# Node-update MLP of the edge loop reworked: residual, bias and ReLU moved between ScalarE and VectorE, node-chain steps rescheduled, and a Sqrt issued ahead of the loop

A Trainium2 kernel in raw Bass, reviewed for correctness before it was run.

## The reference

~~~python
import numpy as np
import jax
import jax.numpy as jnp
def _softmax(x, axis=-1):
    return jax.nn.softmax(x, axis=axis)
def _gelu(x):
    return jax.nn.gelu(x, approximate=True)
def _silu(x):
    return jax.nn.silu(x)
def _sigmoid(x):
    return jax.nn.sigmoid(x)
def _layernorm(x, axis=-1, eps=1e-05):
    m = jnp.mean(x, axis=axis, keepdims=True)
    v = jnp.var(x, axis=axis, keepdims=True)
    return (x - m) / jnp.sqrt(v + eps)
def _scatter_add(tgt, idx, src, axis=0):
    return tgt.at[idx].add(src)
def _segment_sum(src, seg, n):
    return jax.ops.segment_sum(src, seg, n)
kernel_name = 'mk_gnn_resnorm_d2_gnn_r8_ce1a88'
def setup_inputs(seed: int=0):
    np.random.seed(seed)
    _w = jnp.asarray
    def _rec_inputs():
        import jax
        import jax.numpy as jnp
        _gk = jax.random.key(seed)
        x = -0.0003713 + 1 * jax.random.normal(jax.random.fold_in(_gk, 1), (6250, 256), jnp.float32)
        _s = jax.random.randint(jax.random.fold_in(_gk, 2), (100000,), 0, 6250, jnp.int32)
        _d = jax.random.randint(jax.random.fold_in(_gk, 3), (100000,), 0, 6250, jnp.int32)
        _loop = jnp.arange(6250, dtype=jnp.int32)
        src = jnp.concatenate([_s, _d, _loop])
        dst = jnp.concatenate([_d, _s, _loop])
        _o = jnp.argsort(dst, stable=True)
        src = src[_o]
        dst = dst[_o]
        edge_attr_128 = -0.000128692 + 0.999872 * jax.random.normal(jax.random.fold_in(_gk, 12), (206250, 128), jnp.float32)
        edge_attr_64 = -5.3897e-05 + 0.999841 * jax.random.normal(jax.random.fold_in(_gk, 13), (206250, 64), jnp.float32)
        return (x, src, dst, edge_attr_128, edge_attr_64)
    x, src, dst, edge_attr_128, edge_attr_64 = _rec_inputs()
    def _L0_gnn_setup():
        import jax, jax.numpy as jnp
        import numpy as np
        N_NODES = 6250
        N_EDGES = 50000
        D_NODE = 256
        D_EDGE = 64
        LN_EPS = 1e-06
        def _layer_norm(x, scale, bias):
            mu = jnp.mean(x, axis=-1, keepdims=True)
            var = jnp.mean(jnp.square(x - mu), axis=-1, keepdims=True)
            return (x - mu) * jax.lax.rsqrt(var + LN_EPS) * scale + bias
        def _glorot(key, shape):
            fan_in, fan_out = shape
            std = jnp.sqrt(2.0 / (fan_in + fan_out))
            return std * jax.random.normal(key, shape, dtype=jnp.float32)
        def _relu_mlp_skip(x, Ws, bs):
            n = len(Ws)
            for i, (W, b) in enumerate(zip(Ws, bs)):
                y = x @ W + b
                if i < n - 1:
                    y = jax.nn.relu(y)
                x = x + y if y.shape[-1] == x.shape[-1] else y
            return x
        key = jax.random.key(seed)
        ks = jax.random.split(key, 10)
        inp = {'nodes': jax.random.normal(ks[0], (N_NODES, D_NODE), dtype=jnp.float32), 'edges': jax.random.normal(ks[1], (N_EDGES, D_EDGE), dtype=jnp.float32), 'senders': jax.random.randint(ks[2], (N_EDGES,), 0, N_NODES, dtype=jnp.int32), 'receivers': jax.random.randint(ks[3], (N_EDGES,), 0, N_NODES, dtype=jnp.int32), 'W_message': _glorot(ks[4], (D_NODE + D_EDGE, D_NODE)), 'mlp_W0': _glorot(ks[5], (D_NODE, D_NODE)), 'mlp_b0': jnp.zeros((D_NODE,), jnp.float32), 'mlp_W1': _glorot(ks[6], (D_NODE, D_NODE)), 'mlp_b1': jnp.zeros((D_NODE,), jnp.float32), 'mlp_W2': _glorot(ks[7], (D_NODE, D_NODE)), 'mlp_b2': jnp.zeros((D_NODE,), jnp.float32), 'ln_aggr_scale': jnp.ones((D_NODE,), jnp.float32), 'ln_aggr_bias': jnp.zeros((D_NODE,), jnp.float32), 'ln_out_scale': jnp.ones((D_NODE,), jnp.float32), 'ln_out_bias': jnp.zeros((D_NODE,), jnp.float32)}
        return inp
    _L0_gnn_all = _L0_gnn_setup()
    _L0_gnn_in = {k: v for k, v in _L0_gnn_all.items() if k in ('W_message', 'mlp_W0', 'mlp_b0', 'mlp_W1', 'mlp_b1', 'mlp_W2', 'mlp_b2', 'ln_aggr_scale', 'ln_aggr_bias', 'ln_out_scale', 'ln_out_bias')}
    del _L0_gnn_all
    def _L1_gnn_setup():
        import jax, jax.numpy as jnp
        import numpy as np
        SLOPE = 0.2
        N_NODES = 1250
        N_EDGES = 40000
        D_NODE = 256
        D_EDGE = 128
        D_HID = 256
        key = jax.random.key(seed)
        ks = jax.random.split(key, 10)
        node_features = jax.random.normal(ks[0], (N_NODES, D_NODE), dtype=jnp.float32)
        edge_features = jax.random.normal(ks[1], (N_EDGES, D_EDGE), dtype=jnp.float32)
        edge_index = jax.random.randint(ks[2], (2, N_EDGES), 0, N_NODES, dtype=jnp.int64)
        def lin(k, fan_in, fan_out):
            lim = 1.0 / np.sqrt(fan_in)
            kw, kb = jax.random.split(k)
            W = jax.random.uniform(kw, (fan_in, fan_out), minval=-lim, maxval=lim, dtype=jnp.float32)
            b = jax.random.uniform(kb, (fan_out,), minval=-lim, maxval=lim, dtype=jnp.float32)
            return (W, b)
        w_W, w_b = lin(ks[3], D_NODE, D_HID)
        ew_W, ew_b = lin(ks[4], D_EDGE, D_HID)
        a_W, a_b = lin(ks[5], 3 * D_HID, 1)
        return {'node_features': node_features, 'edge_features': edge_features, 'edge_index': edge_index, 'w_W': w_W, 'w_b': w_b, 'ew_W': ew_W, 'ew_b': ew_b, 'a_W': a_W, 'a_b': a_b}
    _L1_gnn_all = _L1_gnn_setup()
    _L1_gnn_in = {k: v for k, v in _L1_gnn_all.items() if k in ('w_W', 'w_b', 'ew_W', 'ew_b', 'a_W', 'a_b')}
    del _L1_gnn_all
    return {'x': x, 'src': src, 'dst': dst, 'edge_attr_128': edge_attr_128, 'edge_attr_64': edge_attr_64, 'L0_gnn_W_message': _L0_gnn_in['W_message'], 'L0_gnn_mlp_W0': _L0_gnn_in['mlp_W0'], 'L0_gnn_mlp_b0': _L0_gnn_in['mlp_b0'], 'L0_gnn_mlp_W1': _L0_gnn_in['mlp_W1'], 'L0_gnn_mlp_b1': _L0_gnn_in['mlp_b1'], 'L0_gnn_mlp_W2': _L0_gnn_in['mlp_W2'], 'L0_gnn_mlp_b2': _L0_gnn_in['mlp_b2'], 'L0_gnn_ln_aggr_scale': _L0_gnn_in['ln_aggr_scale'], 'L0_gnn_ln_aggr_bias': _L0_gnn_in['ln_aggr_bias'], 'L0_gnn_ln_out_scale': _L0_gnn_in['ln_out_scale'], 'L0_gnn_ln_out_bias': _L0_gnn_in['ln_out_bias'], 'L1_gnn_w_W': _L1_gnn_in['w_W'], 'L1_gnn_w_b': _L1_gnn_in['w_b'], 'L1_gnn_ew_W': _L1_gnn_in['ew_W'], 'L1_gnn_ew_b': _L1_gnn_in['ew_b'], 'L1_gnn_a_W': _L1_gnn_in['a_W'], 'L1_gnn_a_b': _L1_gnn_in['a_b']}
def reference(x, src, dst, edge_attr_128, edge_attr_64, L0_gnn_W_message, L0_gnn_mlp_W0, L0_gnn_mlp_b0, L0_gnn_mlp_W1, L0_gnn_mlp_b1, L0_gnn_mlp_W2, L0_gnn_mlp_b2, L0_gnn_ln_aggr_scale, L0_gnn_ln_aggr_bias, L0_gnn_ln_out_scale, L0_gnn_ln_out_bias, L1_gnn_w_W, L1_gnn_w_b, L1_gnn_ew_W, L1_gnn_ew_b, L1_gnn_a_W, L1_gnn_a_b):
    import jax
    import jax.numpy as jnp
    def _L0_gnn_ref(nodes, edges, senders, receivers, W_message, mlp_W0, mlp_b0, mlp_W1, mlp_b1, mlp_W2, mlp_b2, ln_aggr_scale, ln_aggr_bias, ln_out_scale, ln_out_bias):
        import jax, jax.numpy as jnp
        import numpy as np
        N_NODES = 6250
        N_EDGES = 50000
        D_NODE = 256
        D_EDGE = 64
        LN_EPS = 1e-06
        def _layer_norm(x, scale, bias):
            mu = jnp.mean(x, axis=-1, keepdims=True)
            var = jnp.mean(jnp.square(x - mu), axis=-1, keepdims=True)
            return (x - mu) * jax.lax.rsqrt(var + LN_EPS) * scale + bias
        def _glorot(key, shape):
            fan_in, fan_out = shape
            std = jnp.sqrt(2.0 / (fan_in + fan_out))
            return std * jax.random.normal(key, shape, dtype=jnp.float32)
        def _relu_mlp_skip(x, Ws, bs):
            n = len(Ws)
            for i, (W, b) in enumerate(zip(Ws, bs)):
                y = x @ W + b
                if i < n - 1:
                    y = jax.nn.relu(y)
                x = x + y if y.shape[-1] == x.shape[-1] else y
            return x
        total_nodes = nodes.shape[0]
        sender_features = nodes[senders]
        msg_in = jnp.concatenate([sender_features, edges], axis=-1)
        messages = msg_in @ W_message
        agg = jax.ops.segment_sum(messages, receivers, num_segments=total_nodes)
        h = _layer_norm(jax.nn.relu(agg) + nodes, ln_aggr_scale, ln_aggr_bias)
        nodes_out = _relu_mlp_skip(h, [mlp_W0, mlp_W1, mlp_W2], [mlp_b0, mlp_b1, mlp_b2])
        nodes_new = _layer_norm(nodes + nodes_out, ln_out_scale, ln_out_bias)
        return nodes_new
    def _L1_gnn_ref(node_features, edge_features, edge_index, w_W, w_b, ew_W, ew_b, a_W, a_b):
        import jax, jax.numpy as jnp
        import numpy as np
        SLOPE = 0.2
        N_NODES = 1250
        N_EDGES = 40000
        D_NODE = 256
        D_EDGE = 128
        D_HID = 256
        N = node_features.shape[0]
        lrelu = lambda x: jax.nn.leaky_relu(x, negative_slope=SLOPE)
        h = lrelu(node_features @ w_W + w_b)
        edge_h = lrelu(edge_features @ ew_W + ew_b)
        tgt = edge_index[0]
        nbr = edge_index[1]
        h_i = h[tgt]
        h_j = h[nbr]
        e_ij = jnp.concatenate([h_i, h_j, edge_h], axis=-1) @ a_W + a_b
        seg_max = jax.ops.segment_max(e_ij, tgt, num_segments=N)
        ex = jnp.exp(e_ij - seg_max[tgt])
        seg_sum = jax.ops.segment_sum(ex, tgt, num_segments=N)
        alpha = ex / seg_sum[tgt]
        msg = alpha * h_j
        out = jax.ops.segment_sum(msg, tgt, num_segments=N)
        return lrelu(out)
    edge_index = jnp.stack([src, dst])
    x = _layernorm(x + _L0_gnn_ref(x, edge_attr_64, src, dst, L0_gnn_W_message, L0_gnn_mlp_W0, L0_gnn_mlp_b0, L0_gnn_mlp_W1, L0_gnn_mlp_b1, L0_gnn_mlp_W2, L0_gnn_mlp_b2, L0_gnn_ln_aggr_scale, L0_gnn_ln_aggr_bias, L0_gnn_ln_out_scale, L0_gnn_ln_out_bias), axis=-1)
    x = _layernorm(x + _L1_gnn_ref(x, edge_attr_128, edge_index, L1_gnn_w_W, L1_gnn_w_b, L1_gnn_ew_W, L1_gnn_ew_b, L1_gnn_a_W, L1_gnn_a_b), axis=-1)
    return x
_drawn_inputs = setup_inputs
def setup_inputs(seed=0):
    import zlib
    import numpy as np
    out = dict(_drawn_inputs(seed))
    spreads = {'L0_gnn_mlp_b0': (0.0, 0.276),
     'L0_gnn_mlp_b1': (0.0, 0.342),
     'L0_gnn_mlp_b2': (0.0, 0.336),
     'L0_gnn_ln_aggr_scale': (1.0, 0.2),
     'L0_gnn_ln_aggr_bias': (0.0, 0.1),
     'L0_gnn_ln_out_scale': (1.0, 0.2),
     'L0_gnn_ln_out_bias': (0.0, 0.1)}
    factors = {'edge_attr_128': 6.929, 'L1_gnn_ew_W': 7.481, 'L1_gnn_ew_b': 37.354, 'L1_gnn_a_W': 5.187}
    for name, (base, spread) in spreads.items():
        noise = np.random.default_rng([zlib.crc32(name.encode()), seed]).standard_normal(out[name].shape)
        drawn = base * np.exp(spread * noise) if base else spread * noise
        out[name] = jnp.asarray(drawn.astype(out[name].dtype))
    for name, factor in factors.items():
        out[name] = (out[name] * factor).astype(out[name].dtype)
    return out
~~~

## The kernel before

This version passed the check below.

Parts that the change does not touch are left out, as marked.

~~~python
from contextlib import ExitStack
import concourse.bass as bass
from concourse import mybir
ALU = mybir.AluOpType
ACT = mybir.ActivationFunctionType
F32 = mybir.dt.float32
BF16 = mybir.dt.bfloat16
I32 = mybir.dt.int32
U32 = mybir.dt.uint32
U16 = mybir.dt.uint16
AX = mybir.AxisListType
P = 128
GC = 7
TURN = 4
L = 16
U = 2
TILES = L * U
EB = 4
SUMS = (5, 5, 5, 4, 4, 4, 4, 4)
HR = 4
SA = sum(SUMS)
NB_SUMS = len(SUMS)
SLOPE = 0.2
LN_EPS = 1e-6
RES_EPS = 1e-5
MASKED = -1e38
WHOLE = 12582912.0
LOWEST = -1e37
# ... lines 29 to 37 left out
def build(nc, a, n_nodes, n_edges):
    z = sizes(n_nodes, n_edges)
    NT, NB, GP, RT, EP, NPM, NCH = (z[n] for n in ("tiles", "blocks", "gp", "rec_tiles", "passes", "most_passes", "chunks"))
    USED, NTA = z["used"], z["sum_tiles"]
    NH = NB + 1
    D = a["x"].shape[1]
    DE0 = a["edge64"].shape[2]
    W0 = D + DE0
    KC = D // P
    HW = D + 2
    NS = NT // L
    NGC = RT // GC
    RC = -(-(RT + P) // P)
    SPAN = RC * P * P
    DUMP = RT * P
    FAR = 4096.0
    DST = 1 << (NB * P - 1).bit_length()
    NBP = NB + NB % 2
    N2 = 2 * NBP
    assert N2 <= P
    nodetab = nc.dram_tensor("nodetab", [NH * P, HW], F32, kind="Internal").ap()
    x1_rows = nc.dram_tensor("x1_rows", [NH * P, D], F32, kind="Internal").ap()
    recs = nc.dram_tensor("recs", [2 * SPAN, 1], F32, kind="Internal").ap()
    with ExitStack() as top:
        def sb(name, shape, dt=F32, ctx=top):
            return ctx.enter_context(nc.sbuf_tensor(name, shape, dt))
        def sem(name, ctx=top):
            return ctx.enter_context(nc.semaphore(name))
# ... lines 66 to 71 left out
        def stage_sem(name):
            return nc.alloc_semaphore(name=name)
        pairs = [top.enter_context(nc.psum_tensor(f"bank{i}", [P, 1024], F32)) for i in range(4)]
# ... lines 75 to 120 left out
        with ExitStack() as ctx:
# ... lines 122 to 187 left out
            PACK = 512 // NB
            PIECES = [(n, c, min(512, NPM - c)) for n in range(2) for c in range(0, NPM, 512)]
# ... lines 190 to 201 left out
            def _(pool):
                nc.gpsimd.iota(iota_i[:], pattern=[[1, P]], base=0, channel_multiplier=0).then_inc(iota_done, 1)
                nc.gpsimd.iota(lane_i[:], pattern=[[1, 1]], base=0, channel_multiplier=1).then_inc(iota_done, 1)
                nc.gpsimd.iota(gnum_i[:], pattern=[[1, GP]], base=0, channel_multiplier=GP).then_inc(iota_done, 1)
                nc.gpsimd.iota(gnum_ci[:], pattern=[[1, max(NGC, NPM)]], base=0, channel_multiplier=0).then_inc(iota_done, 1)
                pool.wait_ge(cand_ready, 1)
                nc.gpsimd.partition_all_reduce(best[:].rearrange("p a b -> p (a b)"), cand[:].rearrange("p a b -> p (a b)"),
                                               P, bass.bass_isa.ReduceOp.max).then_inc(best_ready, 1)
            @block.tensor
            def _(pe):
# ... lines 212 to 235 left out
            def _(dve):
# ... lines 237 to 284 left out
                link(v.tensor_tensor(ge[:], le[:], over_blocks(gmax[:]), ALU.mult))
                link(v.tensor_reduce(cand[:, 1, :], ge[:], AX.X, ALU.max))
                v.memset(lo[:], 0.0).then_inc(cand_ready, 1)
                link(v.tensor_copy(dst_f[:], dst_i[:, 0:NTA]))
# ... lines 289 to 303 left out
                link(v.tensor_tensor(cnt[:, 0:NB], best[:, 0, :], lo[:], ALU.subtract))
                link(v.tensor_scalar(cnt[:, 0:NB], cnt[:, 0:NB], 1.0, None, ALU.max))
                wide = [P, NB, NCH]
                link(v.tensor_tensor(over_j[:], cnt[:, 0:NB].unsqueeze(2).to_broadcast(wide), steps[:].unsqueeze(1).to_broadcast(wide),
# ... lines 308 to 310 left out
                link(v.tensor_copy(last_col[:], cum[:, NB - 1:NB]))
                link(v.tensor_scalar(passes[:], last_col[:], float(EP), None, ALU.max))
                link(v.tensor_tensor(first[:, 0:NB], cum[:, 0:NB], cnt[:, 0:NB], ALU.subtract))
                link(v.memset(begin[:], float(NTA)))
# ... lines 315 to 325 left out
                for j, (n, c, many) in enumerate(PIECES):
                    dve.wait_ge(tables_ready, j + 1)
                    out = block_f[:, c + 1:c + 1 + many] if n == 0 else jumps_p[:, c:c + many]
                    v.tensor_copy(out, banks[4 + j % 4][:, 0:many]).then_inc(tables_kept, 1)
                dve.wait_ge(tables_kept, len(PIECES))
# ... lines 331 to 367 left out
                link(v.tensor_copy(at_all[:, 0:U], dump[:].to_broadcast([P, U])))
                link(v.tensor_reduce(most[:], cnt_bc[:], AX.X, ALU.max))
                link(v.tensor_scalar(most[:], most[:], float(P - 1), None, ALU.add))
                link(v.tensor_copy(q_end[:], most[:]))
                link(v.tensor_scalar(q_end[:], q_end[:], 7, None, ALU.logical_shift_right))
                link(v.tensor_scalar(most[:], q_end[:], 1.0, None, ALU.max))
                link(v.memset(has[:], 0.0))
                link(v.tensor_tensor_scan(q_cum[:], most[:], has[:], 0.0, ALU.add, ALU.add))
# ... lines 376 to 384 left out
                link(v.tensor_scalar(turns_i[:], turns_i[:], TURN.bit_length() - 1, None, ALU.logical_shift_right))
                link(v.tensor_scalar(c_turns[:, 0:1], turns_i[:], 2, None, ALU.max))
                link(v.tensor_scalar(c_turns[:, 1:2], c_turns[:, 0:1], 1, None, ALU.subtract))
                link(v.tensor_copy(c_block[:], banks[2][:, 0:NGC]))
        with ExitStack() as ctx:
# ... lines 390 to 393 left out
            ab_col = sb("ab_col", [P, 1], F32, ctx)
            w_msg = sb("w_msg", [P, KC + 1, D], F32, ctx)
            w_mlp = sb("w_mlp", [P, 3, KC, D], F32, ctx)
            b_mlp = sb("b_mlp", [P, 3, KC], F32, ctx)
            w_node = sb("w_node", [P, KC, D], F32, ctx)
            rows = sb("rows", [P, SA, W0], F32, ctx)
            row["a_edge"], row["ew_b"] = rows[:, 0, 0:D], rows[:, 1, 0:D]
            hot = [sb(f"hot{u}", [P, max(SUMS), P], F32, ctx) for u in range(HR)]
            picked = [sb(f"picked{j}", [P, max(SUMS)], I32, ctx) for j in range(NB_SUMS)]
            rel = sb("rel", [P, SA], F32, ctx)
            base_cur = sb("base_cur", [P, 1], F32, ctx)
# ... lines 405 to 413 left out
            HALF = (NBP + L) // 2
# ... lines 415 to 424 left out
            sorted_bf = sb("sorted_bf", [P, 3, N2], BF16, ctx)
            r_rest = sb("r_rest", [P, TILES], F32, ctx)
            out_rows = [sb(f"out_rows{u}", [P, P], F32, ctx) for u in range(U)]
            at_now = [sb(f"at_now{u}", [P, 1], I32, ctx) for u in range(U)]
            x_blk = sb("x_blk", [P, D], F32, ctx)
            s_cur = sb("s_cur", [P, W0], F32, ctx)
            s_t = sb("s_t", [P, (KC + 1) * P], F32, ctx)
            u_n = sb("u_n", [P, D], F32, ctx)
            u2 = sb("u2", [P, D], F32, ctx)
            stats = sb("stats", [P, 6], F32, ctx)
            mv = sb("mv", [P, 2], F32, ctx)
            rstd = sb("rstd", [P, 1], F32, ctx)
            std = sb("std", [P, 1], F32, ctx)
            eps = [sb(f"eps{n}", [P, 1], F32, ctx) for n in range(3)]
            h_t = sb("h_t", [P, KC, P], F32, ctx)
            y_t = s_t[:, 0:KC * P].rearrange("p (c n) -> p c n", c=KC)
            x1_cur = u_n
            x1_t = h_t
            tab = sb("tab", [P, HW], F32, ctx)
            p_cur = sb("p_cur", [P, 1], F32, ctx)
            w_in = sem("w_in", ctx)
            consts = sem("consts", ctx)
            dve_done = sem("dve_done2", ctx)
            f_in = [sem(f"f_in{k}", ctx) for k in range(2)]
            x_in = [sem(f"x_in{j}", ctx) for j in range(NB_SUMS)]
            e_in = [sem(f"e_in{j}", ctx) for j in range(NB_SUMS)]
            o = {n: sem(n, ctx) for n in (
                "y_ready", "logit_ready", "hb_ready", "tri_ready", "tri_kept", "paired", "looked", "halved", "ranked",
                "slot_ready", "tagged_ready", "sorted", "rows_ready", "at_ready", "summed", "hot_ready",
                "picked_ready", "tot_ready", "base_ready", "rel_ready", "go_ready", "keys_ready", "folded", "packed", "turned", "parts_ready", "seeded", "primed")}
            rows_out = sem("rows_out", ctx)
            nx = {n: sem("n_" + n, ctx) for n in (
                "x", "s", "sps", "st", "agg", "h0", "h0ps", "h0t", "y0", "y1", "y2", "act0", "act1", "act2",
                "res0", "res1", "res2", "back", "x1", "x1ps", "x1t", "hid", "tab", "tab_out", "x1_out", "dve", "p", "var", "std")}
            block = ctx.enter_context(nc.Block())
            TR, ND, YT = banks[7][:, 0:(KC + 1) * P], banks[7][:, 0:D], banks[7][:, D:2 * D]
            TRI = banks[4][:, 0:N2]
            LOGITS = (banks[0], banks[1], banks[2], banks[3], banks[6])
            RING = [b for many in (5, 4, 5, 4, 5, 4, 5) for b in range(many)]
            assert len(RING) == TILES
            SINCE = [next(n for n in range(1, TILES + 1) if RING[(kk - n) % TILES] == RING[kk]) for kk in range(TILES)]
            def logits_of(kk):
                return LOGITS[RING[kk % TILES]][:, 0:D + 2]
            SORT, TURNED, S_PS = banks[4][:, 0:3 * N2], banks[4][0:N2, 3 * N2:3 * N2 + P], banks[5][:, 0:W0]
            assert 3 * N2 + P <= 512
            Y0, LOG0, SUM0 = 2 * EB, max(n - kk for kk, n in enumerate(SINCE)), NB_SUMS
            STARTS = [sum(SUMS[:j]) for j in range(NB_SUMS)]
            BATCH = [j for j, n in enumerate(SUMS) for _ in range(n)]
            FIRST, LAST = 3, 30
            SUM_AT = [FIRST + s * (LAST - FIRST + 1) // SA for s in range(SA)]
            def count_of(eng):
                return eng.value_load(passes[0:1, 0:1], min_val=EP, max_val=NPM - 1)
            def block_at(eng, p):
                return eng.value_load(block_i[:, bass.ds(p, 1)], min_val=0, max_val=NB)
            def tile_at(eng, p):
                return eng.value_load(tile_i[:, bass.ds(p, 1)], min_val=0, max_val=USED)
            def edges_at(eng, p):
                return eng.value_load(edges_i[:, bass.ds(p, 1)], min_val=0, max_val=EP + 1)
            @block.sync
            def _(sp):
# ... lines 485 to 491 left out
                load(ab_col[:], a["a_b"].to_broadcast([P, 1]))
                for c in range(KC):
                    load(w_msg[:, c, :], a["W_message"][c * P:(c + 1) * P, :])
                    load(w_node[:, c, :], a["w_W"][c * P:(c + 1) * P, :])
                    for n in range(3):
                        load(w_mlp[:, n, c, :], a[f"mlp_W{n}"][c * P:(c + 1) * P, :])
                load(w_msg[0:DE0, KC, :], a["W_message"][D:D + DE0, :])
                for n in range(3):
                    load(b_mlp[:, n, :], a[f"mlp_b{n}"])
                def load_x(p):
                    sp.wait_ge(nx["x1"], p)
                    d = block_at(sp, p)
                    sp.dma_start(x_blk[:], a["x"][bass.ds(d * P, P), :]).then_inc(nx["x"], 16)
# ... lines 505 to 516 left out
                load_x(n)
                wait_alone(sp, (nx["tab_out"], n * 16 + 16))
            W_LOADS = 1 + 3 + 6 + 1 + KC * 5 + 1 + 3
            @block.gpsimd
# ... lines 521 to 548 left out
            def _(pe):
# ... lines 550 to 598 left out
                def turn_rows(w, u):
# ... lines 600 to 602 left out
                    ins.then_inc(o["turned"], 1)
                def turn_s(d):
                    pe.wait_ge(nx["s"], d + 1)
                    for c in range(KC):
                        nc.tensor.transpose(TR[:, c * P:(c + 1) * P], s_cur[:, c * P:(c + 1) * P], ident[:])
                    nc.tensor.transpose(TR[0:DE0, KC * P:(KC + 1) * P], s_cur[:, D:W0], ident[:]).then_inc(nx["sps"], 1)
                def messages(d):
                    pe.wait_ge(nx["st"], d + 1)
                    for c in range(KC):
                        mm(ND[:, 0:D], s_t[:, c * P:(c + 1) * P], w_msg[:, c, :], start=(c == 0), stop=False)
                    mm(ND[:, 0:D], s_t[0:DE0, KC * P:(KC + 1) * P], w_msg[0:DE0, KC, :], start=False,
                       stop=True).then_inc(nx["agg"], 1)
                def turn(out, src, done):
                    for c in range(KC):
                        ins = nc.tensor.transpose(out[:, c * P:(c + 1) * P], src(c), ident[:])
                    ins.then_inc(nx[done], 1)
                def layer(n, before):
                    def fn(d):
                        pe.wait_ge(nx[before], d + 1)
                        for m in range(KC):
                            for c in range(KC):
                                ins = mm(YT[:, m * P:(m + 1) * P], w_mlp[:, n, c, m * P:(m + 1) * P], h_t[:, c, :],
                                         start=(c == 0), stop=(c == KC - 1))
                        ins.then_inc(nx[f"y{n}"], 1)
                    return fn
                def turn_h0(d):
                    pe.wait_ge(nx["h0"], d + 1)
                    turn(YT, lambda c: u_n[:, c * P:(c + 1) * P], "h0ps")
                def back(d):
                    pe.wait_ge(nx["res2"], d + 1)
                    turn(ND, lambda c: h_t[:, c, :], "back")
                def turn_x1(d):
                    pe.wait_ge(nx["x1"], d + 1)
                    turn(YT, lambda c: x1_cur[:, c * P:(c + 1) * P], "x1ps")
                def hidden(d):
                    pe.wait_ge(nx["x1t"], d + 1)
                    for c in range(KC):
                        ins = mm(ND[:, 0:D], x1_t[:, c, :], w_node[:, c, :], start=(c == 0), stop=(c == KC - 1))
                    ins.then_inc(nx["hid"], 1)
                node = {3: turn_s, 5: messages, 9: turn_h0, 11: layer(0, "h0t"), 14: layer(1, "res0"), 17: layer(2, "res1"), 20: back,
                        27: turn_x1, 29: hidden}
                def body(p):
                    for kk in range(TILES):
                        edge(p, kk)
                        add_rows(p, kk)
                        for u, first in enumerate((4, 12)):
                            if first <= kk < first + 4:
                                sort(p, u, tuple(range((kk - first) * 4, (kk - first) * 4 + 4)))
                        if kk == 9:
                            triangle(p)
                        if kk in (9, 17):
                            turn_rows(p, (9, 17).index(kk))
                        if kk in node:
                            node[kk](p)
                for bank in LOGITS:
                    ins = mm(bank[:, 0:D + 2], ones[:], w_edge[:], start=True, stop=True)
# ... lines 659 to 662 left out
                for u in range(U):
                    sort(n, u, tuple(range(L)), last=True)
                    turn_rows(n, u)
                for kk in sorted(node):
                    node[kk](n)
            @block.scalar
            def _(act):
# ... lines 670 to 672 left out
                AHEAD = 3
# ... lines 674 to 679 left out
                    s.copy(starts[:].rearrange("p u b -> p (u b)"), TRI).then_inc(o["tri_kept"], 1)
                def pack(w, u):
                    act.wait_ge(o["sorted"], w * U + (u + 1))
                    s.copy(sorted_bf[:].rearrange("p n c -> p (n c)"), SORT).then_inc(o["packed"], 1)
                def keep_rows(w, u):
                    act.wait_ge(o["turned"], w * U + (u + 1))
                    act.wait_ge(rows_out, w * (U * 16) + (u + 1) * 16)
                    s.copy(out_rows[u][0:N2, :], TURNED).then_inc(o["rows_ready"], 1)
                def take_s(d):
                    act.wait_ge(nx["sps"], d + 1)
                    s.copy(s_t[:, 0:KC * P], TR[:, 0:KC * P])
                    s.copy(s_t[0:DE0, KC * P:(KC + 1) * P], TR[0:DE0, KC * P:(KC + 1) * P]).then_inc(nx["st"], 1)
                def take_h0(d):
                    act.wait_ge(nx["h0ps"], d + 1)
                    s.copy(h_t[:].rearrange("p c n -> p (c n)"), YT).then_inc(nx["h0t"], 1)
                def layer(n):
                    def fn(d):
                        act.wait_ge(nx[f"y{n}"], d + 1)
                        for m in range(KC):
                            ins = s.activation(y_t[:, m, :], YT[:, m * P:(m + 1) * P], ACT.Relu if n < 2 else ACT.Identity,
                                               bias=b_mlp[:, n, m:m + 1])
                        ins.then_inc(nx[f"act{n}"], 1)
                    return fn
                def take_x1(d):
                    act.wait_ge(nx["x1ps"], d + 1)
                    s.copy(x1_t[:].rearrange("p c n -> p (c n)"), YT).then_inc(nx["x1t"], 1)
                    at = block_at(act, d)
                    act.dma_start(x1_rows[bass.ds(at * P, P), :], x1_cur[:]).then_inc(nx["x1_out"], 16)
                def take_p(d):
                    at = block_at(act, d)
                    act.wait_ge(nx["tab"], d + 1)
                    act.dma_start(nodetab[bass.ds(at * P, P), :], tab[:]).then_inc(nx["tab_out"], 16)
                    s.activation(p_all[:, bass.ds(at, 1)], p_cur[:], ACT.Identity, bias=ab_col[:, 0:1]).then_inc(nx["p"], 1)
                def deviation(*norms):
                    def fn(d):
                        for n in norms:
                            act.wait_ge(nx["var"], d * 3 + n + 1)
                            s.activation(std[:], mv[:, 1:2], ACT.Sqrt, bias=eps[n][:, 0:1]).then_inc(nx["std"], 1)
                    return fn
                node = {4: take_s, 6: deviation(0), 10: take_h0, 12: layer(0), 15: layer(1), 18: layer(2), 21: deviation(1), 23: deviation(2),
                        28: take_x1, 31: take_p}
                def body(p):
                    for kk in range(TILES):
                        seed(p, kk + AHEAD)
                        if kk in (8, 16):
                            pack(p, (8, 16).index(kk))
                        if kk in (10, 18):
                            keep_rows(p, (10, 18).index(kk))
                        if kk == 10:
                            keep_triangle(p)
                        if kk in node:
                            node[kk](p)
                act.wait_ge(o["primed"], 1)
                for kk in range(AHEAD):
                    seed(0, kk)
                n = count_of(act)
                with act.Fori(0, n) as p:
                    body(p)
                for u in range(U):
                    pack(n, u)
                    keep_rows(n, u)
                for kk in sorted(node):
                    node[kk](n)
                wait_alone(act, (nx["p"], n + 1), (nx["x1_out"], n * 16 + 16))
            @block.vector
            def _(dve):
                v = nc.vector
                done = [0]
# ... lines 748 to 750 left out
                    dve.wait_ge(dve_done, done[0])
                flat = "p t n -> p (t n)"
                junk = hot[0][:].rearrange(flat)[:, 0:D]
                link(v.memset(tab[:], 1.0))
                for n, e in enumerate((LN_EPS, LN_EPS, RES_EPS)):
                    link(v.memset(eps[n][:], e))
                link(v.tensor_tensor(not_after[:], iota[:, 0:L].unsqueeze(1).to_broadcast([P, L, L]),
                                     iota[:, 0:L].unsqueeze(2).to_broadcast([P, L, L]), ALU.is_le))
                link(v.memset(slot[:], 0.0))
                link(v.memset(tagged[:], 0.0))
                link(v.memset(hb[:], 0.0))
                link(v.memset(r_cur[:], 0.0))
                link(v.memset(r_rest[:], 0.0))
                link(v.memset(s_cur[:], 0.0))
                dve.wait_ge(w_in, W_LOADS * 16)
                link(v.tensor_tensor_reduce(junk, w_edge[:, 0:D], row["a_edge"], 1.0, 0.0, ALU.mult, ALU.add,
                                            w_edge[:, D:D + 1]))
                link(v.tensor_scalar(a_relu[:, 0:D], row["a_edge"], 1.0 - SLOPE, None, ALU.mult))
                link(v.memset(a_relu[:, D:D + 1], 1.0))
                link(v.memset(a_relu[:, D + 1:D + 2], -1.0))
                link(v.tensor_copy(b_edge[:, 0:D], row["ew_b"]))
                link(v.tensor_tensor_reduce(junk, row["ew_b"], row["a_edge"], 1.0, 0.0, ALU.mult, ALU.add,
                                            b_edge[:, D:D + 1]))
                link(v.tensor_scalar(w_edge[:, D:D + 1], w_edge[:, D:D + 1], SLOPE, None, ALU.mult))
                link(v.tensor_scalar(b_edge[:, D:D + 1], b_edge[:, D:D + 1], SLOPE, None, ALU.mult))
                for t in (w_edge, b_edge):
                    link(v.tensor_scalar(t[:, D + 1:D + 2], t[:, D:D + 1], -1.0, None, ALU.mult))
                v.memset(rstd[:], 0.0).then_inc(consts, 1)
                def find(p, at):
                    wait_alone(dve, (o["tagged_ready"], p + 1))
                    v.tensor_tensor(in_pairs(hb[:]), pairs_over(iota_b[:], TILES), over_pairs(hi_two[:, bass.ds(at, TILES), :], NBP),
                                    ALU.is_equal).then_inc(o["hb_ready"], 1)
                def totals(p, n):
                    many = L // 2 >> n
                    if n == 0:
                        wait_alone(dve, (o["hb_ready"], p + 1))
                        by_group = hb[:].rearrange("p (u t) b -> p u t b", u=U)
                        low, high = by_group[:, :, 0:many, :], by_group[:, :, many:L, :]
                    else:
                        wait_alone(dve, (o["folded"], p * 2 + n))
                        low, high = fold[:, :, 0:many, :], fold[:, :, many:2 * many, :]
                    v.tensor_tensor(fold[:, :, 0:many, :], low, high, ALU.add).then_inc(o["folded" if n < 2 else "tot_ready"], 1)
                def in_lane(p, u, at):
                    pairs = hi_two[:, bass.ds(at + u * L, L), :]
# ... lines 795 to 820 left out
                SLOT_TILES = TILES // 4
# ... lines 822 to 834 left out
                def upper(t):
                    return t[:].bitcast(BF16)[:, 1::2].unsqueeze(2).to_broadcast([P, TILES, 2])
                def split_logits(w, at):
                    wait_alone(dve, (o["logit_ready"], w * TILES + LOG0))
# ... lines 839 to 853 left out
                def edge(p, kk):
                    dve.wait_ge(o["y_ready"], p * TILES + (kk + 1 + Y0))
                    v.scalar_tensor_tensor(unused[:, kk % EB, :], logits_of(kk), 0.0, a_relu[:], ALU.max, ALU.mult,
                                           accum_out=r_cur[:, kk:kk + 1]).then_inc(o["logit_ready"], 1)
                def pick(p, j, tile):
# ... lines 859 to 877 left out
                def take_sums(p):
                    dve.wait_ge(o["summed"], p * NB_SUMS + (NB_SUMS + SUM0))
                    dve.wait_ge(nx["sps"], p + 1)
                    wait_alone(dve, (o["go_ready"], p + 1))
                    v.scalar_tensor_tensor(s_cur[:], s_cur[:], go[:, 0:1], S_PS, ALU.mult, ALU.add).then_inc(nx["s"], 1)
                NDV = 16
# ... lines 884 to 888 left out
                def measure(d):
                    step(d, v.bn_stats(stats[:], u2[:]))
                    v.bn_aggr(mv[:], stats[:]).then_inc(nx["var"], 1)
                def scaled(d, n):
                    dve.wait_ge(nx["std"], d * 3 + n + 1)
                    step(d, v.reciprocal(rstd[:], std[:]))
                def add_x(d):
                    dve.wait_ge(nx["agg"], d + 1)
                    dve.wait_ge(nx["x"], d * 16 + 16)
                    step(d, v.scalar_tensor_tensor(u2[:], ND[:, 0:D], 0.0, x_blk[:], ALU.max, ALU.add))
                    measure(d)
                def first_norm(d):
                    scaled(d, 0)
                    step(d, v.scalar_tensor_tensor(u2[:], u2[:], mv[:, 0:1], row["aggr_scale"], ALU.subtract, ALU.mult))
                    dve.wait_ge(nx["x1_out"], d * 16)
                    v.scalar_tensor_tensor(u_n[:], u2[:], rstd[:, 0:1], row["aggr_bias"], ALU.mult, ALU.add).then_inc(nx["h0"], 1)
                def residual(n):
                    def fn(d):
                        dve.wait_ge(nx[f"act{n}"], d + 1)
                        v.tensor_tensor(h_t[:], h_t[:], y_t, ALU.add).then_inc(nx[f"res{n}"], 1)
                    return fn
                def out_sum(d):
                    dve.wait_ge(nx["back"], d + 1)
                    step(d, v.tensor_tensor(u2[:], ND[:, 0:D], x_blk[:], ALU.add))
                    measure(d)
                def out_norm(d):
                    scaled(d, 1)
                    step(d, v.scalar_tensor_tensor(u2[:], u2[:], mv[:, 0:1], row["out_scale"], ALU.subtract, ALU.mult))
                    step(d, v.scalar_tensor_tensor(u2[:], u2[:], rstd[:, 0:1], row["out_bias"], ALU.mult, ALU.add))
                    step(d, v.tensor_tensor(u2[:], u2[:], x_blk[:], ALU.add))
                    measure(d)
                def last_norm(d):
                    scaled(d, 2)
                    dve.wait_ge(nx["p"], d)
                    v.tensor_scalar(x1_cur[:], u2[:], mv[:, 0:1], rstd[:, 0:1], ALU.subtract, ALU.mult).then_inc(nx["x1"], 1)
                def table(d):
                    dve.wait_ge(nx["hid"], d + 1)
                    dve.wait_ge(nx["tab_out"], d * 16)
                    step(d, v.tensor_tensor(u2[:], ND[:, 0:D], row["w_b"], ALU.add))
                    step(d, v.scalar_tensor_tensor(tab[:, 0:D], u2[:], SLOPE, u2[:], ALU.mult, ALU.max))
                    step(d, v.tensor_tensor_reduce(u2[:], tab[:, 0:D], row["a_nbr"], 1.0, 0.0, ALU.mult, ALU.add,
                                                   tab[:, D:D + 1]))
                    step(d, v.tensor_tensor_reduce(u2[:], tab[:, 0:D], row["a_tgt"], 1.0, 0.0, ALU.mult, ALU.add,
                                                   p_cur[:]))
                    v.memset(stats[:], 0.0).then_inc(nx["tab"], 1)
                    assert count[0] == NDV, count[0]
                node = {5: add_x, 6: first_norm, 11: residual(0), 14: residual(1), 17: residual(2), 20: out_sum, 22: out_norm, 24: last_norm,
                        30: table}
                SUM_KK = [SUM_AT[s] for s in STARTS]
                pick_at = {(SUM_KK[j + 1] + 1 if j + 1 < NB_SUMS else TILES - 1): j for j in range(NB_SUMS)}
                hot_at = {SUM_KK[j - 2] + 1: j for j in range(2, NB_SUMS)}
                def body(p, e, tile):
                    at = e * TILES
                    split_logits(p, at)
                    for kk in range(TILES):
                        edge(p, kk)
                        if kk < 3:
                            tag_logits(p, kk)
                        if kk == 3:
                            find(p, at)
                        if 4 <= kk < 7:
                            totals(p, kk - 4)
# ... lines 951 to 974 left out
                        if kk in pick_at:
                            pick(p + 1, pick_at[kk], tile)
                        if kk in node:
                            node[kk](p)
                        if kk == 24:
                            base_of(p + 1)
# ... lines 981 to 1015 left out
                count[0] = 0
                for kk in sorted(node):
                    node[kk](n)
        early.close()
        with ExitStack() as ctx:
# ... lines 1021 to 1046 left out
            TRI, SORT = banks[6][:, 0:NB], banks[4][0:N2, 0:P]
# ... lines 1048 to 1056 left out
            def _(dve):
                v = nc.vector
                NG_STEPS = 8
# ... lines 1060 to 1086 left out
                def q_now(g):
                    return dve.value_load(q_start[0:1, bass.ds(g, 1)], min_val=0, max_val=NS * (L + 1))
                def again(q):
                    wait_alone(dve, (sorted_ready, q + 1))
# ... lines 1091 to 1156 left out
        with ExitStack() as ctx:
# ... lines 1158 to 1175 left out
            T_PS, M_PS, O_PS = pairs[0:2], banks[4:6], banks[6:8]
# ... lines 1177 to 1181 left out
            CHUNKS = [(n, c, min(4, RC - c)) for n in range(2) for c in range(0, RC, 4)]
# ... lines 1183 to 1197 left out
            BEST, NEW, REST, DIAG = (4, 1), (4, 2), (4, 3), (4, 4)
            DECAY, KEPT = (2, 1), (2, 2)
            def back(i, u, n):
                return (i, u - n) if u >= n else (i - 1, u - n + TURN)
            def wait_group(eng, sems, i, u, n=0, step=(1, 1)):
# ... lines 1203 to 1283 left out
            def _(act):
# ... lines 1285 to 1292 left out
                def decays(i, u):
                    wait_group(act, max_steps, i, u, step=NEW)
                    here = m_all[:, bass.ds(block_of(act, i, u), 1)]
                    s.activation(decay[u][:], m_new[u][:], ACT.Exp, scale=-1.0, bias=here).then_inc(decay_steps[u], 1)
                    wait_alone(act, (decay_steps[u], i * DECAY[0] + DECAY[1]))
                    s.activation(here, m_new[u][:], ACT.Identity).then_inc(decay_steps[u], 1)
                def weights(i, u):
                    wait_group(act, below_ready, i, u)
# ... lines 1301 to 1310 left out
            def _(dve):
# ... lines 1312 to 1335 left out
                def maximum(i, u, first):
                    wait_group(dve, turned, i, u)
                    v.tensor_reduce(best[u][:], T_PS[u % 2][:, 0:GC * P], AX.X, ALU.max).then_inc(max_steps[u], 1)
                    d = block_of(dve, i, u)
                    p_here = p_all[:, bass.ds(d, 1)]
# ... lines 1341 to 1343 left out
                    v.scalar_tensor_tensor(m_new[u][:], best[u][:], p_here, m_all[:, bass.ds(d, 1)], ALU.add,
                                           ALU.max).then_inc(max_steps[u], 1)
                    wait_group(dve, max_steps, i, u, step=NEW)
                    v.tensor_tensor(m_rest[u][:], m_new[u][:], p_here, ALU.subtract).then_inc(max_steps[u], 1)
# ... lines 1348 to 1374 left out
        with ExitStack() as ctx:
# ... lines 1376 to 1394 left out
            LAST = n_nodes - (NB - 1) * P
            SPANS = [(b, min(b + 7, NB)) for b in range(0, NB, 7)]
# ... lines 1397 to 1399 left out
            def _(sp):
                for c, (b0, b1) in enumerate(SPANS):
# ... lines 1402 to 1406 left out
                    if b1 == NB:
                        sp.dma_start(a["out"][(NB - 1) * P:n_nodes, :], o_all[0:LAST, NB - 1, 0:D]).then_inc(out_done, 16)
                sp.wait_ge(out_done, (len(SPANS) + (1 if SPANS[-1][1] - SPANS[-1][0] > 1 else 0)) * 16)
            @block.gpsimd
            def _(pool):
# ... lines 1412 to 1415 left out
            def _(act):
                s = nc.scalar
                def scale(c):
# ... lines 1419 to 1421 left out
                    ins.then_inc(scaled, 1)
                def deviation(c):
                    b0, b1 = SPANS[c]
                    act.wait_ge(var_ready, c + 1)
                    s.activation(std[:, b0:b1], mv[:, b0:b1, 1], ACT.Sqrt, bias=eps[:, 0:1]).then_inc(std_ready, 1)
                def finish(c):
                    b0, b1 = SPANS[c]
# ... lines 1429 to 1441 left out
            def _(dve):
                v = nc.vector
                def bend(c):
                    rows = rows_of(*SPANS[c])
                    dve.wait_ge(scaled, c + 1)
                    v.scalar_tensor_tensor(rows, rows, SLOPE, rows, ALU.mult, ALU.max).then_inc(bent, 1)
                def measure(c):
                    b0, b1 = SPANS[c]
# ... lines 1450 to 1457 left out
                def shifts(c):
                    b0, b1 = SPANS[c]
                    dve.wait_ge(std_ready, c + 1)
                    v.reciprocal(rstd[:, b0:b1], std[:, b0:b1]).then_inc(rstd_ready, 1)
                    dve.wait_ge(rstd_ready, c + 1)
                    v.scalar_tensor_tensor(shift[:, b0:b1], mv[:, b0:b1, 0], -1.0, rstd[:, b0:b1], ALU.mult, ALU.mult
                                           ).then_inc(shift_ready, 1)
                v.memset(eps[:], RES_EPS).then_inc(inv_ready, 1)
                v.tensor_scalar(inv[:], o_all[:, 0:NB, D + 1], 1e-30, None, ALU.max).then_inc(inv_ready, 1)
                dve.wait_ge(inv_ready, 2)
                v.reciprocal(inv[:], inv[:]).then_inc(inv_ready, 1)
# ... lines 1469 to 1507 left out
def kernel(**inputs):
# ... lines 1509 to 1514 left out
    a = {k: nc.dram_tensor(f"in_{k}", v.shape, mybir.dt.from_np(v.dtype), kind="ExternalInput").ap()
         for k, v in arrays.items()}
    a["out"] = nc.dram_tensor("out", inputs["x"].shape, F32, kind="ExternalOutput").ap()
# ... lines 1518 to 1521 left out
~~~

## The change

The change shortens the serial node chain in each pass. ScalarE no longer evaluates `relu(y + b)` after each matmul. It computes `h + b` while TensorE is still multiplying, and VectorE then forms `max(y, -b) + (h + b)` straight from PSUM, with the last layer as `(y + b) + h`. The node steps move to later tile slots to fit the new latencies, and one Sqrt before the loop brings its activation table in early.

~~~diff
--- before.py
+++ after.py
@@ -436,9 +436,10 @@
             rstd = sb("rstd", [P, 1], F32, ctx)
             std = sb("std", [P, 1], F32, ctx)
             eps = [sb(f"eps{n}", [P, 1], F32, ctx) for n in range(3)]
             h_t = sb("h_t", [P, KC, P], F32, ctx)
-            y_t = s_t[:, 0:KC * P].rearrange("p (c n) -> p c n", c=KC)
+            lifted = s_t[:, 0:KC * P].rearrange("p (c n) -> p c n", c=KC)
+            b_low = sb("b_low", [P, 2, KC], F32, ctx)
             x1_cur = u_n
             x1_t = h_t
             tab = sb("tab", [P, HW], F32, ctx)
             p_cur = sb("p_cur", [P, 1], F32, ctx)
@@ -453,10 +454,10 @@
                 "slot_ready", "tagged_ready", "sorted", "rows_ready", "at_ready", "summed", "hot_ready",
                 "picked_ready", "tot_ready", "base_ready", "rel_ready", "go_ready", "keys_ready", "folded", "packed", "turned", "parts_ready", "seeded", "primed")}
             rows_out = sem("rows_out", ctx)
             nx = {n: sem("n_" + n, ctx) for n in (
-                "x", "s", "sps", "st", "agg", "h0", "h0ps", "h0t", "y0", "y1", "y2", "act0", "act1", "act2",
-                "res0", "res1", "res2", "back", "x1", "x1ps", "x1t", "hid", "tab", "tab_out", "x1_out", "dve", "p", "var", "std")}
+                "x", "s", "sps", "st", "agg", "h0", "h0ps", "h0t", "y0", "y1", "y2", "lift0", "lift1",
+                "res0", "res1", "res2", "back", "x1", "x1ps", "x1t", "hid", "tab", "tab_out", "x1_out", "dve", "p", "var", "std", "root")}
             block = ctx.enter_context(nc.Block())
             TR, ND, YT = banks[7][:, 0:(KC + 1) * P], banks[7][:, 0:D], banks[7][:, D:2 * D]
             TRI = banks[4][:, 0:N2]
             LOGITS = (banks[0], banks[1], banks[2], banks[3], banks[6])
@@ -638,10 +639,10 @@
                     pe.wait_ge(nx["x1t"], d + 1)
                     for c in range(KC):
                         ins = mm(ND[:, 0:D], x1_t[:, c, :], w_node[:, c, :], start=(c == 0), stop=(c == KC - 1))
                     ins.then_inc(nx["hid"], 1)
-                node = {3: turn_s, 5: messages, 9: turn_h0, 11: layer(0, "h0t"), 14: layer(1, "res0"), 17: layer(2, "res1"), 20: back,
-                        27: turn_x1, 29: hidden}
+                node = {3: turn_s, 5: messages, 10: turn_h0, 12: layer(0, "h0t"), 15: layer(1, "res0"), 18: layer(2, "res1"), 21: back,
+                        28: turn_x1, 30: hidden}
                 def body(p):
                     for kk in range(TILES):
                         edge(p, kk)
                         add_rows(p, kk)
@@ -691,16 +692,18 @@
                     s.copy(s_t[0:DE0, KC * P:(KC + 1) * P], TR[0:DE0, KC * P:(KC + 1) * P]).then_inc(nx["st"], 1)
                 def take_h0(d):
                     act.wait_ge(nx["h0ps"], d + 1)
                     s.copy(h_t[:].rearrange("p c n -> p (c n)"), YT).then_inc(nx["h0t"], 1)
-                def layer(n):
-                    def fn(d):
-                        act.wait_ge(nx[f"y{n}"], d + 1)
-                        for m in range(KC):
-                            ins = s.activation(y_t[:, m, :], YT[:, m * P:(m + 1) * P], ACT.Relu if n < 2 else ACT.Identity,
-                                               bias=b_mlp[:, n, m:m + 1])
-                        ins.then_inc(nx[f"act{n}"], 1)
-                    return fn
+                def lift_h0(d):
+                    act.wait_ge(nx["h0t"], d + 1)
+                    for m in range(KC):
+                        ins = s.activation(lifted[:, m, :], h_t[:, m, :], ACT.Identity, bias=b_mlp[:, 0, m:m + 1])
+                    ins.then_inc(nx["lift0"], 1)
+                def lift_h1(d):
+                    act.wait_ge(nx["res0"], d + 1)
+                    for m in range(KC):
+                        ins = s.activation(lifted[:, m, :], h_t[:, m, :], ACT.Identity, bias=b_mlp[:, 1, m:m + 1])
+                    ins.then_inc(nx["lift1"], 1)
                 def take_x1(d):
                     act.wait_ge(nx["x1ps"], d + 1)
                     s.copy(x1_t[:].rearrange("p c n -> p (c n)"), YT).then_inc(nx["x1t"], 1)
                     at = block_at(act, d)
@@ -715,10 +718,10 @@
                         for n in norms:
                             act.wait_ge(nx["var"], d * 3 + n + 1)
                             s.activation(std[:], mv[:, 1:2], ACT.Sqrt, bias=eps[n][:, 0:1]).then_inc(nx["std"], 1)
                     return fn
-                node = {4: take_s, 6: deviation(0), 10: take_h0, 12: layer(0), 15: layer(1), 18: layer(2), 21: deviation(1), 23: deviation(2),
-                        28: take_x1, 31: take_p}
+                node = {4: take_s, 7: deviation(0), 11: take_h0, 12: lift_h0, 15: lift_h1, 23: deviation(1), 25: deviation(2),
+                        29: take_x1, 31: take_p}
                 def body(p):
                     for kk in range(TILES):
                         seed(p, kk + AHEAD)
                         if kk in (8, 16):
@@ -728,8 +731,10 @@
                         if kk == 10:
                             keep_triangle(p)
                         if kk in node:
                             node[kk](p)
+                s.activation(std[:], eps[0][:], ACT.Sqrt, bias=eps[0][:, 0:1]).then_inc(nx["root"], 1)
+                act.wait_ge(nx["root"], 1)
                 act.wait_ge(o["primed"], 1)
                 for kk in range(AHEAD):
                     seed(0, kk)
                 n = count_of(act)
@@ -762,8 +767,9 @@
                 link(v.memset(r_cur[:], 0.0))
                 link(v.memset(r_rest[:], 0.0))
                 link(v.memset(s_cur[:], 0.0))
                 dve.wait_ge(w_in, W_LOADS * 16)
+                link(v.tensor_scalar(b_low[:], b_mlp[:, 0:2, :], -1.0, None, ALU.mult))
                 link(v.tensor_tensor_reduce(junk, w_edge[:, 0:D], row["a_edge"], 1.0, 0.0, ALU.mult, ALU.add,
                                             w_edge[:, D:D + 1]))
                 link(v.tensor_scalar(a_relu[:, 0:D], row["a_edge"], 1.0 - SLOPE, None, ALU.mult))
                 link(v.memset(a_relu[:, D:D + 1], 1.0))
@@ -903,10 +909,18 @@
                     dve.wait_ge(nx["x1_out"], d * 16)
                     v.scalar_tensor_tensor(u_n[:], u2[:], rstd[:, 0:1], row["aggr_bias"], ALU.mult, ALU.add).then_inc(nx["h0"], 1)
                 def residual(n):
                     def fn(d):
-                        dve.wait_ge(nx[f"act{n}"], d + 1)
-                        v.tensor_tensor(h_t[:], h_t[:], y_t, ALU.add).then_inc(nx[f"res{n}"], 1)
+                        dve.wait_ge(nx[f"y{n}"], d + 1)
+                        if n < 2:
+                            dve.wait_ge(nx[f"lift{n}"], d + 1)
+                        for m in range(KC):
+                            y = YT[:, m * P:(m + 1) * P]
+                            if n < 2:
+                                ins = v.scalar_tensor_tensor(h_t[:, m, :], y, b_low[:, n, m:m + 1], lifted[:, m, :], ALU.max, ALU.add)
+                            else:
+                                ins = v.scalar_tensor_tensor(h_t[:, m, :], y, b_mlp[:, n, m:m + 1], h_t[:, m, :], ALU.add, ALU.add)
+                        ins.then_inc(nx[f"res{n}"], 1)
                     return fn
                 def out_sum(d):
                     dve.wait_ge(nx["back"], d + 1)
                     step(d, v.tensor_tensor(u2[:], ND[:, 0:D], x_blk[:], ALU.add))
@@ -931,9 +945,9 @@
                     step(d, v.tensor_tensor_reduce(u2[:], tab[:, 0:D], row["a_tgt"], 1.0, 0.0, ALU.mult, ALU.add,
                                                    p_cur[:]))
                     v.memset(stats[:], 0.0).then_inc(nx["tab"], 1)
                     assert count[0] == NDV, count[0]
-                node = {5: add_x, 6: first_norm, 11: residual(0), 14: residual(1), 17: residual(2), 20: out_sum, 22: out_norm, 24: last_norm,
+                node = {5: add_x, 7: first_norm, 12: residual(0), 15: residual(1), 18: residual(2), 21: out_sum, 23: out_norm, 25: last_norm,
                         30: table}
                 SUM_KK = [SUM_AT[s] for s in STARTS]
                 pick_at = {(SUM_KK[j + 1] + 1 if j + 1 < NB_SUMS else TILES - 1): j for j in range(NB_SUMS)}
                 hot_at = {SUM_KK[j - 2] + 1: j for j in range(2, NB_SUMS)}
~~~

## The check

The check is the build for the chip, then a run in the instruction-level simulator with its race detector on. The run must end, and the outputs must be finite and agree with the reference within bounds. The ways it can end:

A. it passes
B. a data race: two accesses to the same memory (SBUF, PSUM or DRAM) that nothing orders, a PSUM bank conflict among them
C. a semaphore race: a wait that different increments can meet, or an increment or clear that is not ordered with a wait and can change what the wait sees
D. deadlock or hang: instructions wait on each other for ever, whether the build finds the cycle, the simulator stops, or the run times out
E. NaN or inf turns up in an output or on the way
F. wrong values: finite, but they differ from the reference by more than the check allows
G. a read of memory that was never written or still holds another tile's data, or an access out of bounds
H. the build refuses the kernel: no space, an operand or instruction that the hardware rules do not allow, or a check of the builder such as low-precision accumulation
I. the chip stops the program with an error

## The review, before the run

**Algebra.** `max(y, -b) + (h + b)` equals `h + relu(y + b)`, and the `n == 2` branch gives `h + y + b`, as in the reference. `b_low` is `-b_mlp[:, 0:2, :]`, so index `[n, m]` matches the old bias layout. The extra rounding is about one fp32 ulp.

**h_t.**
- `take_h0` writes it and signals `h0t`. `lift_h0` waits on that same semaphore on its own engine, and `layer(0)` waits on it too.
- `residual(0)` overwrites it only after `y0` (TensorE has finished reading) and `lift0` (ScalarE has finished reading).
- `layer(1)` and `lift_h1` wait on `res0`, and `residual(1)` waits on `y1` and `lift1`.
- `residual(2)` reads and writes it in place. Its same-engine read of `residual(1)`'s result is ordered through `res1` → `layer(2)` → `y2`.

**lifted, an alias of s_t.**
- Its earlier reader `messages` ends with `agg`, which precedes `var`, `std`, `h0`, `h0ps` and `h0t`.
- `lift_h1` rewrites it after `res0`.
- The next `take_s` waits on `sps` from TensorE, which has already passed `back` and so `res2`. `residual(1)` has then finished reading.
- Only the last of two instructions increments the semaphore. `take_s` already relies on that.

**Bank 7.** TR, ND and YT share it. VectorE now reads YT where ScalarE did. The next TensorE write to the bank is `layer(1)`, `layer(2)` or `back`, behind `res0`, `res1` or `res2`. The lifts touch only SBUF, so no two engines meet in the bank. Each VectorE instruction has one PSUM input.

**Counts.** `lift0`, `lift1`, `res*` and `y*` each rise once per trip and once more in the epilogue, and the waits are `d + 1`. `act0` to `act2` leave and `lift0`, `lift1`, `root` arrive, so the semaphore total is unchanged. The `step` calls still sum to 2+2+2+5+1+4 = 16 = `NDV`.

**Deadlock by slot order.** ScalarE slot kk first seeds tile kk+3. The smallest `SINCE` is 4, so it needs at most VectorE's edge kk−1. Each VectorE wait on ScalarE is therefore safe if the ScalarE slot is at most one later.
- `first_norm` 7 waits on ScalarE 7.
- `residual(0)` 12 waits on TensorE 12 and ScalarE 12. Those go back through ScalarE 11 and TensorE 10 to VectorE 7.
- `residual(1)` 15 waits on TensorE 15 and ScalarE 15. Seed 18 needs edge 14, which is already past, and `res0` came at 12.
- `residual(2)` 18 waits on TensorE 18, which passes `turn_rows` at 17 and so `pack` at ScalarE 16. That sits behind `lift_h1`, which needs only VectorE 12.
- `out_norm` 23 and `last_norm` 25 wait on ScalarE 23 and 25. Seeds 26 and 28 need edges 21 and 24.
- x1 goes 25 → 28 → 29 → 30 → 30 → 31.
- The one-hot batches that TensorE needs at 15, 18, 21, 25 and 27 come from VectorE 8, 12, 16, 19 and 22.
- The epilogue runs the same order. No cycle found.

**Prologue.** `b_low` is written after VectorE's `w_in` wait and is linked. ScalarE's use of `b_mlp` follows VectorE's `w_in` wait through the h0 chain. The new tile costs 16 bytes per partition.

**Least trusted place.** `s.activation(std[:], eps[0][:], ACT.Sqrt, ...)` stands before `act.wait_ge(o["primed"], 1)` and reads `eps[0]`, which VectorE memsets in its prologue. It is ordered only if ScalarE has already waited on `consts` (or something equal) in the three hidden lines at the top of its block.

TensorE must have such a wait above its definitions, because its priming matmuls read `w_edge` with no wait just before them. ScalarE reads `b_edge`, `b_mlp` and `ab_col`. Three lines fit `s = nc.scalar` plus waits on `w_in` and `consts`. The `eps` memsets are linked ahead of the `consts` increment, so that wait would cover the read. Without it this is an unordered read of memory still being initialised. The write to `std` is closed by the wait on `root`, and sqrt(2e-6) is finite.

Chances: A 80%, B 9%, C 1%, D 3%, E 1%, F 1%, G 2%, H 2%, I 1%.

Forecast: A

## The result

The version passed the check.

## An earlier try

An earlier version of this change failed with a data race:

~~~text
PsumBankConflict: PSUM bank conflict (core 0): PE WRITE(bank3) and the earlier Activation READ(bank3) both use PSUM bank 7, partitions 0-31, and nothing orders them: the earlier instruction is Activation instruction #36 and engine PE is only synchronized with Activation instructions through #34. Two engines may not access one 2048-byte PSUM bank within the same 32-partition quadrant at the same time, reads included and whether or not their bytes overlap (here partitions 0-127 on Activation and 0-127 on PE): the bank is one single-ported RAM per partition and the hardware does not arbitrate. On trn2 the NEFF runs to completion and NRT reports TRAINIUM_NC_ERROR_TYPE_PSUM_COLLISION (NRT_EXEC_COMPLETED_WITH_ERR, code 1004), a colliding read can return corrupted data and a colliding Activation or DVE write is mostly dropped; measured for every pairing of a PE write, an Activation read or write and a DVE read or write in one block, clean across quadrants and across banks. Order the two with a semaphore wait, or put them on different banks. (neuron-cc's scheduler fences such pairs, in a pass concourse does not run; Tile serializes the accesses to each PSUM bank.)
[cut]
~~~

From that version to this one:

~~~diff
--- before.py
+++ after.py
@@ -687,20 +687,22 @@
                     act.wait_ge(rows_out, w * (U * 16) + (u + 1) * 16)
                     s.copy(out_rows[u][0:N2, :], TURNED).then_inc(o["rows_ready"], 1)
                 def take_s(d):
                     act.wait_ge(nx["sps"], d + 1)
                     s.copy(s_t[:, 0:KC * P], TR[:, 0:KC * P])
                     s.copy(s_t[0:DE0, KC * P:(KC + 1) * P], TR[0:DE0, KC * P:(KC + 1) * P]).then_inc(nx["st"], 1)
                 def take_h0(d):
                     act.wait_ge(nx["h0ps"], d + 1)
                     s.copy(h_t[:].rearrange("p c n -> p (c n)"), YT).then_inc(nx["h0t"], 1)
+                def lift_h0(d):
+                    act.wait_ge(nx["h0t"], d + 1)
                     for m in range(KC):
-                        ins = s.activation(lifted[:, m, :], YT[:, m * P:(m + 1) * P], ACT.Identity, bias=b_mlp[:, 0, m:m + 1])
+                        ins = s.activation(lifted[:, m, :], h_t[:, m, :], ACT.Identity, bias=b_mlp[:, 0, m:m + 1])
                     ins.then_inc(nx["lift0"], 1)
                 def lift_h1(d):
                     act.wait_ge(nx["res0"], d + 1)
                     for m in range(KC):
                         ins = s.activation(lifted[:, m, :], h_t[:, m, :], ACT.Identity, bias=b_mlp[:, 1, m:m + 1])
                     ins.then_inc(nx["lift1"], 1)
                 def take_x1(d):
                     act.wait_ge(nx["x1ps"], d + 1)
                     s.copy(x1_t[:].rearrange("p c n -> p (c n)"), YT).then_inc(nx["x1t"], 1)
@@ -711,19 +713,19 @@
                     act.wait_ge(nx["tab"], d + 1)
                     act.dma_start(nodetab[bass.ds(at * P, P), :], tab[:]).then_inc(nx["tab_out"], 16)
                     s.activation(p_all[:, bass.ds(at, 1)], p_cur[:], ACT.Identity, bias=ab_col[:, 0:1]).then_inc(nx["p"], 1)
                 def deviation(*norms):
                     def fn(d):
                         for n in norms:
                             act.wait_ge(nx["var"], d * 3 + n + 1)
                             s.activation(std[:], mv[:, 1:2], ACT.Sqrt, bias=eps[n][:, 0:1]).then_inc(nx["std"], 1)
                     return fn
-                node = {4: take_s, 7: deviation(0), 11: take_h0, 14: lift_h1, 23: deviation(1), 25: deviation(2),
+                node = {4: take_s, 7: deviation(0), 11: take_h0, 12: lift_h0, 15: lift_h1, 23: deviation(1), 25: deviation(2),
                         29: take_x1, 31: take_p}
                 def body(p):
                     for kk in range(TILES):
                         seed(p, kk + AHEAD)
                         if kk in (8, 16):
                             pack(p, (8, 16).index(kk))
                         if kk in (10, 18):
                             keep_rows(p, (10, 18).index(kk))
                         if kk == 10:
~~~

## Why

**Bank 7, the place that broke before.** In the earlier try, `take_h0` copied `YT` into `h_t` and raised `h0t` on that copy. It then read `YT` twice more for `lifted`. `layer(0)` waits on `h0t` alone (`pe.wait_ge(nx[before], d + 1)`), so TensorE could start writing `YT` while those reads were in flight.

The tool names that pair: a PE write and an Activation read on "PSUM bank 7", with PE "only synchronized with Activation instructions through #34" and the read at #36. With `KC` = 2, a copy followed by two activations fits #34, #35 and #36. That mapping is inferred from the code. The lift would also have risked reading layer 0's product in place of `h0`, because both use the same bytes.

In this version the lift reads SBUF: `s.activation(lifted[:, m, :], h_t[:, m, :], ...)`. The copy is now ScalarE's last read of `YT` before `layer(0)` may write, so `h0t` releases the bank truthfully. VectorE's new reads of `YT` are released by `res0`, `res1` and `res2`, on which `layer(1)`, `layer(2)` and `back` wait.

**h_t, now read by one more engine.** The move to SBUF creates two new needs.
- - The lift reads what an earlier ScalarE instruction wrote, and `act.wait_ge(nx["h0t"], d + 1)` orders that. The Trainium skill's page "VectorE: DVE Perf Modes" reports stale same-engine reads without a semaphore on VectorE, and on ScalarE for an accumulator output used as the next instruction's scale; it does not list this plain ScalarE copy and read.
- `residual(0)` overwrites `h_t`, so it must follow the lift. `dve.wait_ge(nx[f"lift{n}"], d + 1)` covers both the read of `lifted` and the overwrite of `h_t`. A wait on `y0` alone would leave both open (not run).

**lifted, which is s_t under another name.** `messages` finishes reading `s_t` before `agg`, and the lift comes behind `agg`, `var`, `std`, `h0` and `h0ps`. `lift_h1` rewrites `lifted` only after `res0`. The next `take_s` waits on `sps`. TensorE raises that after passing `back`, which waits on `res2`, so `residual(1)` has read `lifted` by then.

**Operands and algebra.** Each VectorE instruction in `residual` takes one tensor from PSUM, `YT`, and one from SBUF. `max(y, -b) + (h + b)` is `h + relu(y + b)`, and `b_low` holds `-b` for layers 0 and 1. A positive `b_low` would have given finite but wrong values (not run).

**Counts and order.** `lift0`, `lift1`, `y*` and `res*` each rise once per trip and once in the epilogue, against waits for `d + 1`. The residuals do not go through `step`, so `NDV` stays 16. By the slot arithmetic, a VectorE node step waits within its pass on a ScalarE slot no later than its own, and that slot's seed needs only an earlier edge. The run ended, which agrees.

**What the evidence does not settle.** The line that orders the early Sqrt's read of `eps[0]` after its memset is among those left out; the passing run shows only that no race was reported there. From the earlier try to this one, `lift_h0` also got slot 12 and `lift_h1` moved from 14 to 15. No run separates those moves from the change of operand. Putting the release on the last `YT` read would also have ordered the bank (not run). The wait on `root` was not removed on its own. No timing is shown, so the gain is unproven.

## On a chip

The run shows no unordered bank access. The Trainium skill's page "PSUM — Partial Sum Buffer" says the chip would report such a collision as an error status, with wrong data possible, rather than stall. Whether the early Sqrt saves a table load, and how the chip's Sqrt approximation, which the page "ScalarE: Activation LUTs" calls loosely budgeted, moves the result against the bounds, rests on nothing shown.

## The review in hindsight

The forecast was right. The deciding step was the bank 7 paragraph: "The lifts touch only SBUF, so no two engines meet in the bank." That is exactly the property the earlier try lacked. The h_t list goes with it, because it found the second duty of the `lift0` wait: `residual(0)` overwrites `h_t` only after "ScalarE has finished reading".

The place named as least trusted, the read of `eps[0]` before the `primed` wait, drew no report. The review said openly that its order depends on hidden lines, and the reasoning from the linked memsets to `consts` was sound as far as the print goes.

There is one real slip, without effect. The review lists the slots where TensorE needs the one-hot batches as "15, 18, 21, 25 and 27". `SUMS` adds to 35 and `STARTS` holds 27 for batch 6. `SUM_AT` then gives 3 + 27·28//35 = 24, not 25. `hot_at` builds that batch at VectorE slot 19, so the conclusion stands.

## What to carry to other kernels

When a semaphore on one instruction releases a PSUM bank, check that no later instruction of the same engine still reads that bank before the other engine writes. This matters most when a second consumer is appended after the signalling copy. Moving that consumer to an SBUF copy takes it off the bank, but then the copy needs its own two orders: one before the same-engine read (a wait or an explicit drain), and one before whoever overwrites it.
